# A change to a kernel

A Trainium2 kernel in raw Bass. Each change is traced through the code before it is run; then its result is given, and at the end why.

## The inputs

The reference program's inputs, by name, type and shape:

~~~text
x: float32 [8, 256, 512]
ctx_2048: float32 [8, 256, 512]
L0_xattn_Wq: float32 [256, 256]
L0_xattn_bq: float32 [256]
L0_xattn_Wk: float32 [256, 256]
L0_xattn_bk: float32 [256]
L0_xattn_Wv: float32 [256, 256]
L0_xattn_bv: float32 [256]
L0_xattn_Wo: float32 [256, 256]
L0_xattn_bo: float32 [256]
L0_ffn_rms_weight: float32 [512]
L0_ffn_router_w: float32 [512, 8]
L0_ffn_w_gate: float32 [8, 512, 256]
L0_ffn_w_up: float32 [8, 512, 256]
L0_ffn_w_down: float32 [8, 256, 512]
L0_ffn_sw_gate: float32 [512, 256]
L0_ffn_sw_up: float32 [512, 256]
L0_ffn_sw_down: float32 [256, 512]
~~~

## The kernel

This version passes the check below. Parts that the changes do not touch are left out, as marked.

~~~python
from contextlib import ExitStack
import concourse.bass as bass
from concourse import mybir
ALU = mybir.AluOpType
ACT = mybir.ActivationFunctionType
BF16 = mybir.dt.bfloat16
F32 = mybir.dt.float32
F32R = mybir.dt.float32r
I32 = mybir.dt.int32
AX_X = mybir.AxisListType.X
P = 128
B, C, T = 8, 256, 512
KCH = 16
SCALE = float(KCH) ** -0.5
HALVES = 2 * B
HH = 8
CT = C // P
TT = T // P
# ... lines 19 to 33 left out
FIRST = 3
NBUF = 4
LN_EPS, RMS_EPS = 1e-5, 1e-6
E, F, D = 8, 256, T
FT, DT = F // P, D // P
NTILE = B * C // P
TOPK = 2
BLOCKS = NTILE * TOPK + E - 1
GT = 4
GROUPS = NTILE // GT
STORED = 8
YCUT = 2
DY = D // YCUT
def xattn_ffn_kernel(nc, x, ctxt, wqkv_t, wo_t, bias_cols, rms_w, router_t, gate_up, down,
                     sh_gate_up, sh_down, *outs):
    x_t = x.rearrange("b (o p) t -> b p o t", p=P)
    c_t = ctxt.rearrange("b (o p) t -> b p o t", p=P)
    parts_dram = nc.dram_tensor("parts_dram", [NBUF, 2, PARTS, P, T], F32, kind="Internal").ap()
    den_dram = nc.dram_tensor("den_dram", [HH, T], F32, kind="Internal").ap()
    rec_dram = nc.dram_tensor("rec_dram", [HH, T], F32, kind="Internal").ap()
    num_dram = nc.dram_tensor("num_dram", [HH // GH, GH, KCH, T], F32, kind="Internal").ap()
    h_rows = nc.dram_tensor("h_rows", [NTILE * P + P, D], F32, kind="Internal").ap()
    out_t = [out[0:NTILE * P, :].rearrange("(n p) t -> n p t", p=P) for out in outs]
    rows_dram = nc.dram_tensor("rows_dram", [NBUF, PARTS, HH * TT, P], F32, kind="Internal").ap()
    with ExitStack() as outer:
        def sem(name):
            return outer.enter_context(nc.semaphore(name))
        def sb(name, shape, dt=F32, stack=outer):
# ... lines 62 to 68 stand in the diff
        rs_a = sb("rs_a", [P, B * CT])
        rs_b = sb("rs_b", [P, B * CT])
        rs_c = sb("rs_c", [P, B * CT])
        with ExitStack() as same_place:
            pv_raw = sb("pv_raw", [P, 2, HH // GH, T], F32, same_place)
        act_parts = sb("act_parts", [P, 2 * HH // GH * T], F32R)
        with ExitStack() as same_place:
            attn = sb("attn", [P, 2, CT, T], F32, same_place)
        attn_low = sb("attn_low", [P, 2, CT, T], F32R)
        recip = sb("recip", [P, T])
        den = sb("den", [P, HH * T // P])
        bo_all = sb("bo_all", [P, CT])
        bias = sb("bias", [P, 4, CT])
        bqk, bo_col, bv_col = bias[:, 0:2, :], bias[:, 2, :], bias[:, 3, :]
        w_o = sb("w_o", [P, CT, C])
        warm = sb("warm", [P, 1])
        with ExitStack() as same_place:
            sh_gu = sb("sh_gu", [P, DT, 2 * F], F32, same_place)
        c_high = sb("c_high", [P, 2, CT, T], F32R)
        with ExitStack() as same_place:
# ... lines 89 to 95 stand in the diff
            rows_or_down = sb("rows_or_down", [P, NTILE * D], F32, same_place)
        stacks = sb("stacks", [P, NTILE * D], F32R)
        with ExitStack() as same_place:
            early = sb("early", [P, NTILE * D], F32, same_place)
        down_high = sb("down_high", [P, NTILE * D], F32R)
        front_ps = outer.enter_context(nc.psum_tensor("front_ps", [P, 3, T], F32))
        tr_ps = front_ps[:, 0:2, :]
        lg_ps = front_ps[:, 2, 0:NTILE * E].rearrange("p (t e) -> p t e", e=E)
        h_all = rows_or_down[:, :].rearrange("p (t d) -> p t d", d=D)
        ht_all = early[:, :].rearrange("p (g a t) -> p g a t", a=DT, t=GT * P)
        h_part = sem("h_part")
        h_ready = sem("h_ready")
        h_stored = sem("h_stored")
        h_turned = sem("h_turned")
        ht_ready = sem("ht_ready")
        lg_ready = sem("lg_ready")
        attn_ctx = ExitStack()
        def asb(name, shape, dt=F32):
            return sb(name, shape, dt, attn_ctx)
        def aps(name, shape, dt=F32):
            return attn_ctx.enter_context(nc.psum_tensor(name, shape, dt))
        STACK = PAIRS * T
        taken = {"early": 0}
        def piece(size):
            low = taken["early"]
            taken["early"] = low + size
            return early[:, low:low + size]
        def stack(name, i):
            if i < 2:
                low = STACK * (i + 2 * (name == "k_stack"))
                return stacks[:, low:low + STACK].rearrange("p (h t) -> p h t", t=T)
            return asb(f"{name}{i}", [P, PAIRS, T], F32R)
        q_stack = [stack("q_stack", i) for i in range(NBUF)]
# ... lines 129 to 135 stand in the diff
        xn_low = down_high[:, 2 * CT * T:3 * CT * T].rearrange("p (o t) -> p o t", t=T)
        qk32 = piece(2 * T).rearrange("p (i t) -> p i t", t=T)
        parts = piece(2 * PARTS * T).bitcast(F32R).rearrange("p (i s t) -> p i s t", i=2, t=T)
        v_t = [piece(TT * HH * 32).rearrange("p (s h k) -> p s h k", s=TT, k=32) for i in range(2)]
        v_t += [asb(f"v_t{i}", [P, TT, HH, 32]) for i in range(2, NBUF)]
        probs = asb("probs", [P, 2, 4, T])
        negmax = asb("negmax", [P, 2, HH * TT])
        nm_parts = asb("nm_parts", [HH * TT, PARTS, P], F32R)
        with ExitStack() as same_place:
            w_t = sb("w_t", [P, 3, CT, C], F32, same_place)
        w_low = asb("w_low", [P, 3, CT, C], F32R)
        w_high = asb("w_high", [P, 3, CT, C], F32R)
        smax_ps = front_ps
        st_ps = aps("st_ps", [P, STBUF, T])
        pv_ps = aps("pv_ps", [P, T])
        proj_ps = aps("proj_ps", [P, T])
        ident_ready = sem("ident_ready")
        v_ones = sem("v_ones")
        w_loaded = sem("w_loaded")
        wv_loaded = sem("wv_loaded")
        wo_loaded = sem("wo_loaded")
        b_loaded = sem("b_loaded")
        c_loaded = [sem(f"c_loaded{i}") for i in range(2)]
        x_loaded = [sem(f"x_loaded{b}") for b in range(B)]
# ... lines 160 to 163 left out
        scale_ready = sem("scale_ready")
# ... lines 165 to 168 left out
        attn_high_ready = sem("attn_high_ready")
        attn_split = sem("attn_split")
# ... lines 171 to 177 left out
        low_ready = sem("low_ready")
# ... lines 179 to 188 left out
        nm_parts_ready = sem("nm_parts_ready")
# ... lines 190 to 196 left out
        zeros_ready = sem("zeros_ready")
        dump_cleared = sem("dump_cleared")
# ... lines 199 to 206 left out
        y_ready = sem("y_ready")
# ... lines 208 to 210 left out
        FIRST_UNITS = (2, 4, 8, 10)
# ... lines 212 to 216 left out
        def value_batch(s):
            return s // 2 + 1 if s % 2 == 0 and s // 2 + 1 < B else None
# ... lines 219 to 227 left out
        def turns(n):
            return n + 2
        def values_before(s):
            return 2 * min((s - 1) // 2 + 2, B) if s > 0 else 2
# ... lines 232 to 235 left out
        LAST = CT * (B - 1)
        EARLY = LAST - CT
        count = {"step": 0}
        def out_batch(s):
            return (s - 3) // 2 if s % 2 == 1 and s >= 3 else None
# ... lines 241 to 250 left out
        def den_in(sp, n):
            sp.wait_ge(den_written, 16 * (n + 1))
            sp.dma_start(den[:, :], den_dram.rearrange("h (q r) -> (h q) r", r=HH * T // P)
                         ).then_inc(den_loaded, 16)
        def num_in(sp, n):
            sp.wait_ge(num_written, 16 * GH * (n + 1))
            if n >= 4:
                sp.wait_ge(x1_ready, X1_START + CT * (n // 2 - 1))
            sp.dma_start(attn[:, n // 2 % 2, n % 2, :],
                         num_dram.rearrange("g j k t -> (g j k) t")).then_inc(num_loaded, 16)
        def rec_out(sp, n):
            sp.wait_ge(den_inverted, n + 1)
            sp.wait_ge(attn_ready, ATTN_START + n)
            sp.dma_start(rec_dram.rearrange("h (q r) -> (h q) r", r=HH * T // P), den[:, :]
                         ).then_inc(rec_written, 16)
        def rec_in(sp, n):
            sp.wait_ge(rec_written, 16 * (n + 1))
            sp.dma_start(recip[:, :], rec_dram.rearrange("h (o t) -> h o t", o=1).broadcast_to([HH, KCH, T])
                         ).then_inc(rec_loaded, 16)
        def project_out(pe, b, o, kt, bank):
            if kt == 0 and o == 0:
                pe.wait_ge(attn_ready, ATTN_START + 2 * (b + 1))
                pe.wait_ge(vt_copied, values_before(2 * b + 3))
                pe.wait_ge(nm_parts_ready, turns(min(2 * b + 4, HALVES - 1)))
            if kt == 0 and (b > 0 or o > 0):
                pe.wait_ge(x1_ready, X1_START + 2 * b + o)
            cols = slice(o * P, (o + 1) * P)
# ... lines 278 to 286 stand in the diff
                mm = nc.tensor.matmul(bank, w_o[:, kt, cols], attn[:, b % 2, kt, :],
                                      start=(kt == 0), stop=(kt == CT - 1))
            if kt == CT - 1:
                mm.then_inc(y_ready, 1)
        def chained(dve, ins):
            count["step"] += 1
            ins.then_inc(dve_step, 1)
            dve.wait_ge(dve_step, count["step"])
        def row_stats(dve, lo, hi):
            for b in range(lo // CT, hi // CT):
                dve.wait_ge(x_loaded[b], 16)
                for t in range(CT * b, CT * (b + 1)):
                    last = nc.vector.bn_stats(stats[:, t, :], x_sb[:, t, :])
            chained(dve, last)
        def row_variance(dve, lo, hi, scale=1.0, eps=LN_EPS):
            for t in range(lo, hi):
                last = nc.vector.bn_aggr(mv[:, t, :], stats[:, t, :])
            chained(dve, last)
            chained(dve, nc.vector.tensor_scalar(rs_a[:, lo:hi], mv[:, lo:hi, 1], scale, eps, ALU.mult, ALU.add))
        def rstd_guess(dve, lo, hi):
            chained(dve, nc.vector.tensor_scalar(rs_b[:, lo:hi].bitcast(I32), rs_a[:, lo:hi].bitcast(I32), 1, None,
                                                 ALU.arith_shift_right))
            chained(dve, nc.vector.tensor_scalar(rs_b[:, lo:hi].bitcast(I32), rs_b[:, lo:hi].bitcast(I32), -1.0, float(0x5F3759DF),
                                                 ALU.mult, ALU.add))
        def rstd_step(dve, lo, hi, i, done=None):
            chained(dve, nc.vector.tensor_tensor(rs_c[:, lo:hi], rs_b[:, lo:hi], rs_b[:, lo:hi], ALU.mult))
            chained(dve, nc.vector.scalar_tensor_tensor(out=rs_c[:, lo:hi], in0=rs_c[:, lo:hi], scalar=-0.5, in1=rs_a[:, lo:hi],
                                                        op0=ALU.mult, op1=ALU.mult))
            last = nc.vector.scalar_tensor_tensor(out=(rs_b if i < NEWTON - 1 else rstd)[:, lo:hi], in0=rs_c[:, lo:hi], scalar=1.5,
                                                  in1=rs_b[:, lo:hi], op0=ALU.add, op1=ALU.mult)
            if done is None:
                chained(dve, last)
            else:
                last.then_inc(done, 1)
        def row_rstd(dve, lo, hi):
            rstd_guess(dve, lo, hi)
            for i in range(NEWTON):
                rstd_step(dve, lo, hi, i)
# ... lines 325 to 332 left out
        def divide(eng, n):
            eng.wait_ge(rec_loaded, 16 * (n + 1))
            eng.wait_ge(num_loaded, 16 * (n + 1))
            half = attn[:, n // 2 % 2, n % 2, :]
            eng.tensor_tensor(half, half, recip[:, :], ALU.mult).then_inc(attn_ready, 1)
        def residual(dve, b, o, bank):
            dve.wait_ge(y_ready, 2 * b + o + 1)
# ... lines 340 to 345 left out
        def make_h(dve, t):
            nc.vector.scalar_tensor_tensor(out=h_all[:, t, :], in0=x_sb[:, t, :], scalar=mv[:, t, 0:1], in1=rms_bc[:, :],
                                           op0=ALU.subtract, op1=ALU.mult).then_inc(h_part, 1)
# ... lines 349 to 365 left out
        def logits(pe, t):
            pe.wait_ge(ht_ready, t + 1)
            for a in range(DT):
                mm = nc.tensor.matmul(lg_ps[:, t, :], ht_all[:, t // GT, a, t % GT * P:(t % GT + 1) * P], w_rt[:, a, :],
# ... lines 370 to 374 left out
        def rows_half_out(eng, g):
            eng.wait_ge(nm_parts_ready, g + 1)
# ... lines 377 to 385 left out
        with nc.Block() as block:
            @block.sync
            def _(sp):
# ... lines 389 to 397 left out
                def write_part(n, i):
                    sp.wait_ge(low_ready, 2 * n + i + 1)
                    sp.dma_start(parts_dram[n % NBUF, i].rearrange("s p t -> p s t"),
                                 parts[:, i, :, :].bitcast(F32)).then_inc(parts_written[i], 16)
                def load_stack(n, i):
# ... lines 403 to 407 left out
                    for tile in range(TILES):
                        low, high = HALFP * tile, PAIRS * T * tile
                        both = rows[:, :, high:high + PAIRS * T].rearrange("s k f -> (s k) f")
                        one = rows[0, :, high:high + PAIRS * T]
                        two_at, one_at = (low + KCH, low) if i == 0 else (low, low + 2 * KCH)
                        sp.dma_start(dst[two_at:two_at + 2 * KCH, :, :].rearrange("p h t -> p (h t)").bitcast(F32), both
                                     ).then_inc(stack_loaded[n % NBUF], 16)
                        sp.dma_start(dst[one_at:one_at + KCH, :, :].rearrange("p h t -> p (h t)").bitcast(F32), one
                                     ).then_inc(stack_loaded[n % NBUF], 16)
                def rows_out(n):
                    sp.wait_ge(nm_parts_ready, turns(n))
                    sp.dma_start(rows_dram[n % NBUF].rearrange("s r t -> r s t"),
                                 nm_parts[:, :, :].bitcast(F32)).then_inc(rows_written, 16)
                def rows_in(n):
                    sp.wait_ge(rows_written, 16 * turns(n))
                    by_tile = rows_dram[n % NBUF].rearrange("s (g c j) t -> s c g (j t)", g=GROUPS2, c=TILES)
                    for tile in range(TILES):
                        low = HALFP * tile + SROWS
                        sp.dma_start(q_stack[n % NBUF][low:low + PARTS, :, :].rearrange("p (g h) t -> p g (h t)", g=GROUPS2).bitcast(F32),
                                     by_tile[:, tile, :, :]).then_inc(rows_loaded[n % NBUF], 16)
                for n in range(FIRST):
                    for i in range(2):
                        write_part(n, i)
                    for i in range(2):
                        if n < FIRST - 1:
                            load_stack(n, i)
                sp.wait_ge(first_loaded, 16 * TILES)
                rows_half_out(sp, 1)
                load_stack(FIRST - 1, 0)
# ... lines 437 to 444 stand in the diff
                        numerators_out(sp, s - 1)
                        den_in(sp, s - 1)
                        num_in(sp, s - 1)
                    if proj:
                        write_part(s + 3, 0)
                        load_stack(s + 3, 0)
                        write_part(s + 3, 1)
                    if s + 1 < HALVES:
                        rows_out(s + 1)
                    if s > 0:
                        rec_out(sp, s - 1)
                    if s + 1 < HALVES:
                        rows_in(s + 1)
                    if s > 0:
                        rec_in(sp, s - 1)
# ... lines 460 to 465 stand in the diff
                        sp.dma_start(sh_dn[:, :, :], sh_down).then_inc(shared_loaded, 16)
            @block.gpsimd
            def _(pool):
                for b in range(2):
                    nc.gpsimd.dma_start(c_sb[:, b, :, :], c_t[b]).then_inc(c_loaded[b], 16)
                nc.gpsimd.memset(ident[:, :], 0.0).then_inc(ident_ready, 1)
                pool.wait_ge(ident_ready, 1)
                nc.gpsimd.affine_select(out=ident[:, :], in_=ident[:, :], compare_op=ALU.not_equal, fill=1.0,
                                        base=0, pattern=[[-1, P]], channel_multiplier=1).then_inc(ident_ready, 1)
                pool.wait_ge(ident_ready, 2)
                nc.gpsimd.memset(probs[0:PARTS, 0, :, :], 1.0).then_inc(ones_set, 1)
                for i in range(2):
                    nc.gpsimd.memset(v_t[i][:, :, :, KCH:32], 1.0).then_inc(v_ones, 1)
                def high(n, i):
                    pool.wait_ge(qk32_ready, 2 * n + i + 1)
                    pool.wait_ge(parts_written[i], 16 * n)
                    nc.gpsimd.tensor_copy(parts[:, i, 0, :], qk32[:, i, :]).then_inc(high_ready, 1)
                def low(n, i):
                    pool.wait_ge(high_ready, 2 * n + i + 1)
                    nc.gpsimd.tensor_tensor(parts[:, i, 1, :], qk32[:, i, :], parts[:, i, 0, :].bitcast(F32),
                                            ALU.subtract).then_inc(low_ready, 1)
                def normalize(b):
                    pool.wait_ge(qk_ready, 4 * b)
                    pool.wait_ge(xn_ready, 2)
                    if b >= 4:
                        pool.wait_ge(scale_ready, 1)
                    for ct in range(CT):
                        t = CT * b + ct
                        last = nc.gpsimd.tensor_scalar(xn[:, ct, :], x_sb[:, t, :], mv[:, t, 0:1], rstd[:, t:t + 1],
                                                       ALU.subtract, ALU.mult)
                    last.then_inc(xn_ready, 1)
                def split_xn(b):
                    pool.wait_ge(xn_ready, b + 1)
                    nc.gpsimd.tensor_copy(xn_high[:, :, :], xn).then_inc(xn_high_ready, 1)
                    pool.wait_ge(xn_high_ready, b - 1)
# ... lines 501 to 511 stand in the diff
                    pool.wait_ge(c_high_ready, b - 1)
                    nc.gpsimd.tensor_tensor(c_low[:, b % 2, :, :], c_sb[:, b % 2, :, :], c_high[:, b % 2, :, :].bitcast(F32),
                                            ALU.subtract).then_inc(c_split, 1)
                def split_w(i, lo, hi):
                    nc.gpsimd.tensor_copy(w_high[:, lo:hi, :, :], w_t[:, lo:hi, :, :]).then_inc(w_high_ready, 1)
                    pool.wait_ge(w_high_ready, i + 1)
                    nc.gpsimd.tensor_tensor(w_low[:, lo:hi, :, :], w_t[:, lo:hi, :, :], w_high[:, lo:hi, :, :].bitcast(F32),
                                            ALU.subtract).then_inc(w_split, 1)
                for n in range(FIRST):
                    for i in range(2):
                        if n == FIRST - 1:
                            high(n, i)
                        low(n, i)
# ... lines 525 to 530 stand in the diff
                            low(s + 3, i)
                    b = (s + 4) // 2
                    if s % 2 == 0 and b < B:
                        pool.wait_ge(v_ready, 2 * (b - 1))
                        nc.gpsimd.dma_start(c_sb[:, b % 2, :, :], c_t[b]).then_inc(c_loaded[b % 2], 16)
                        normalize(b)
                        split_xn(b)
                        split_c(b)
                    if s == 0:
                        pool.wait_ge(qk_ready, 2 * (FIRST + 1))
                        split_w(0, 0, 2)
                        pool.wait_ge(v_ready, 2 * 2)
                        split_w(1, 2, 3)
                    if s == 1:
                        pool.wait_ge(wo_loaded, 16)
                        nc.gpsimd.tensor_copy(w_o_high[:, :, :], w_o[:, :, :]).then_inc(wo_high_ready, 1)
# ... lines 547 to 554 stand in the diff
                    if s > 0:
                        divide(pool, s - 1)
                    if s == 1:
                        pool.wait_ge(zeros_ready, 1)
                        nc.gpsimd.dma_start(h_rows[NTILE * P:, :], zeros[:, :]).then_inc(dump_cleared, 16)
                        for i in range(YCUT):
                            nc.gpsimd.dma_start(outs[i][NTILE * P:, :], zeros[:, 0:DY]).then_inc(dump_cleared, 16)
                pool.wait_ge(dump_cleared, 16 * (1 + YCUT))
            @block.scalar
            def _(act):
                def qk_bias(n, i):
# ... lines 566 to 573 stand in the diff
                    act.wait_ge(v_ready, 2 * b + r + 1)
                    if b >= 2:
                        act.wait_ge(pv_done, STEPS * (2 * b - 2))
                    pieces = proj_ps[:, :].rearrange("p (s c h k) -> p s c h k", s=2, c=2, k=KCH)
                    for half in range(2):
                        last = nc.scalar.activation(v_t[(2 * b + half) % NBUF][:, 2 * r:2 * r + 2, :, 0:KCH],
                                                    pieces[:, :, half, :, :], ACT.Copy)
                    last.then_inc(vt_copied, 1)
                act.wait_ge(b_loaded, 16)
                nc.scalar.activation(warm[:, :], bias[:, 0, 0:1], ACT.Exp, scale=0.0).then_inc(warmed, 1)
                act.wait_ge(warmed, 1)
                for n in range(2):
                    qk_bias(n, 0)
                    qk_bias(n, 1)
                v_copy(0, 0)
                v_copy(0, 1)
                act.wait_ge(ones_set, 1)
                for i in range(NBUF):
                    for tile in range(TILES):
                        low = HALFP * tile + SROWS
                        act.dma_start(k_stack[i][low:low + PARTS, :, :].bitcast(F32), probs[0:PARTS, 0, :, :]
                                      ).then_inc(ones_loaded, 16)
                qk_bias(2, 0)
                qk_bias(2, 1)
# ... lines 598 to 606 left out
                for s in range(HALVES):
                    proj = s + 3 < HALVES
                    for u in range(UNITS):
# ... lines 610 to 621 left out
                        if value_batch(s) is not None and u - 2 in late_units(s):
# ... lines 623 to 625 left out
            def _(pe):
                pe.wait_ge(zeros_ready, 1)
                for _ in range(4):
                    nc.tensor.matmul(pv_ps[:, :], zeros[:, 0:P], zeros[:, :], start=True, stop=True)
                pe.wait_ge(w_loaded, 16)
                def filler(bank):
                    nc.tensor.matmul(bank, zeros[:, 0:P], zeros[:, 0:bank.shape[-1]], start=True, stop=True)
                def project_qk(n, i, kts=range(CT)):
                    s = n - 3
                    if i == 0 and 0 in kts:
# ... lines 636 to 640 left out
                        if s >= 0:
                            pe.wait_ge(nm_parts_ready, turns(s))
# ... lines 643 to 648 left out
                    if b < 2:
                        src = c_sb[:, b % 2, :, :] if i == 0 else xn
                        for kt in kts:
                            mm = nc.tensor.matmul(proj_ps[:, :], w_t[:, i, kt, cols], src[:, kt, :],
                                                  start=(kt == 0), stop=(kt == CT - 1))
                    else:
# ... lines 655 to 661 left out
                        for kt in kts:
                            for j, (w, src) in enumerate(((w_high, high), (w_high, low), (w_low, high))):
                                mm = nc.tensor.matmul(proj_ps[:, :], w[:, i, kt, cols], src[:, kt, :],
                                                      start=(kt == 0 and j == 0), stop=(kt == CT - 1 and j == PRODUCTS - 1))
                    if CT - 1 in kts:
                        mm.then_inc(qk_ready, 1)
                def project_v(b, r):
# ... lines 669 to 672 left out
                    else:
                        pe.wait_ge(nm_parts_ready, turns(2 * b - 1))
                    for i in range(2):
# ... lines 676 to 679 left out
                        for kt in range(CT):
                            if b < 2:
                                mm = nc.tensor.matmul(there, c_sb[:, b % 2, kt, here], w_t[:, 2, kt, :],
                                                      start=(kt == 0), stop=(kt == CT - 1))
                            else:
                                for j, (src, w) in enumerate(((c_high, w_high), (c_high, w_low), (c_low, w_high))):
                                    mm = nc.tensor.matmul(there, src[:, b % 2, kt, here], w[:, 2, kt, :],
                                                          start=(kt == 0 and j == 0), stop=(kt == CT - 1 and j == PRODUCTS - 1))
# ... lines 688 to 700 left out
                def turn_first(g):
                    if g == 0:
                        pe.wait_ge(qk32_ready, 2 * FIRST)
                    else:
                        pe.wait_ge(nm_parts_ready, 1)
# ... lines 706 to 751 left out
                for o in range(CT):
                    for kt in range(CT):
                        mm = nc.tensor.matmul(st_ps[:, 0, o:o + 1], w_o[:, kt, o * P:(o + 1) * P], bv_col[:, kt:kt + 1],
                                              start=(kt == 0), stop=(kt == CT - 1))
# ... lines 756 to 759 left out
                for u in range(0, UNITS, TILES):
                    max_pass(0, u)
                    max_pass(0, u + 1)
                    if u in FIRST_UNITS:
                        i, kt = FIRST_UNITS.index(u) // CT, FIRST_UNITS.index(u) % CT
                        project_qk(2, i, (kt,))
# ... lines 766 to 774 left out
                    filler(pv_ps[:, :])
                passed = UNITS + AHEAD
                for s in range(HALVES):
                    for u in range(0, UNITS, TILES):
                        scores(s, u)
                        scores(s, u + 1)
                        while passed < maxima_until(s, u):
                            max_pass(passed // UNITS, passed % UNITS)
                            passed += 1
                        if u % GH == 0 and STEPS * s + u // GH >= 1:
                            pv(STEPS * s + u // GH - 1)
                        if s + 3 < HALVES and u in KQ_UNITS:
                            project_qk(s + 3, KQ_UNITS.index(u))
                        if u == turn_unit(s) and s + 1 < HALVES:
                            turn_max(s + 1)
                        if value_batch(s) is not None and u in late_units(s):
                            project_v(value_batch(s), late_units(s).index(u))
                        if out_batch(s) is not None and u in late_units(s):
                            for kt in range(CT):
                                project_out(pe, out_batch(s), late_units(s).index(u), kt, proj_ps[:, :])
                        if s == 0 and u == 0:
                            filler(pv_ps[:, :])
                        if s == 1 and u in (18, 22, 26, 30):
                            pe.wait_ge(nm_parts_ready, turns(s + 1))
                            filler(proj_ps[:, :])
                        if s == HALVES - 2 and u in (2, 6, 10, 14):
                            pe.wait_ge(x1_ready, X1_START + CT * outputs_before(s))
                            if u > turn_unit(s):
                                pe.wait_ge(nm_parts_ready, turns(s + 1))
                            filler(proj_ps[:, :])
                        e = early_step(s, u)
                        if e == 0:
                            pe.wait_ge(front_loaded, 16 * 2)
                        if e is not None and 1 <= e <= EARLY:
                            turn_h(pe, e - 1)
                        if e is not None and 2 <= e <= EARLY + 1:
                            logits(pe, e - 2)
                pv(STEPS * HALVES - 1)
            @block.vector
            def _(dve):
                def normalize(b):
                    if b > 0:
                        dve.wait_ge(qk_ready, 4 * b)
                    for ct in range(CT):
                        t = CT * b + ct
                        last = nc.vector.tensor_scalar(xn[:, ct, :], x_sb[:, t, :], mv[:, t, 0:1], rstd[:, t:t + 1],
                                                       ALU.subtract, ALU.mult)
                    last.then_inc(xn_ready, 1)
                def high(n, i):
                    dve.wait_ge(qk32_ready, 2 * n + i + 1)
                    if n > 0:
                        dve.wait_ge(parts_written[i], 16 * n)
                    nc.vector.tensor_copy(parts[:, i, 0, :], qk32[:, i, :]).then_inc(high_ready, 1)
                def maxima(n, u):
                    dve.wait_ge(s_ready, UNITS * n + u + 1)
                    if u == 0 and n >= 2:
                        dve.wait_ge(nm_turned, turns(n - 2))
# ... lines 832 to 835 left out
                def max_parts(i, units):
# ... lines 837 to 841 left out
                    nc.vector.tensor_tensor(nm_parts[0:units, 1, :], proj_ps[0:units, 0:P], nm_parts[0:units, 0, :].bitcast(F32),
                                            ALU.subtract).then_inc(nm_parts_ready, 1)
                nc.vector.memset(zeros[:, :], 0.0).then_inc(zeros_ready, 1)
# ... lines 845 to 855 left out
                row_variance(dve, CT, 4 * CT)
                row_rstd(dve, CT, 4 * CT)
                normalize(1)
                for u in range(UNITS):
                    maxima(0, u)
                    if u == 1:
                        dve.wait_ge(bo_ready, 1)
                        nc.vector.tensor_tensor(bo_all[:, :], bo_col[:, :], st_ps[:, 0, 0:CT], ALU.add).then_inc(x1_ready, X1_START)
                    if u == HALF_UNITS + 5:
                        max_parts(0, HALF_UNITS)
                for u in range(AHEAD):
                    maxima(1, u)
                    if u == 1:
                        max_parts(1, HALF_UNITS)
                def row_stats_of(b, o):
                    t = CT * b + o
                    dve.wait_ge(x1_ready, X1_START + t + 1)
                    nc.vector.bn_stats(stats[:, t, :], x_sb[:, t, :]).then_inc(stats_ready, 1)
                found = UNITS + AHEAD
                for s in range(HALVES):
                    for u in range(0, UNITS, TILES):
                        while found < maxima_until(s, u):
                            maxima(found // UNITS, found % UNITS)
                            found += 1
# ... lines 880 to 891 stand in the diff
                            max_parts(s + 2, UNITS)
                        if out_batch(s) is not None and u - 2 in late_units(s):
                            residual(dve, out_batch(s), late_units(s).index(u - 2), proj_ps[:, :])
                        if out_batch(s) is not None and u - 4 in late_units(s):
                            row_stats_of(out_batch(s), late_units(s).index(u - 4))
                        if s == HALVES - 2 and u == 0:
                            dve.wait_ge(stats_ready, EARLY)
                            dve.wait_ge(xn_ready, B)
                            token_variance(dve, 0, EARLY)
                        if s == HALVES - 2 and u == 2:
                            rstd_guess(dve, 0, EARLY)
                        if s == HALVES - 2 and u in (4, 6, 8):
                            rstd_step(dve, 0, EARLY, (u - 4) // 2)
                        e = early_step(s, u)
                        if e == 0:
                            dve.wait_ge(front_loaded, 16 * 2)
                            dve.wait_ge(st_ready, UNITS * (HALVES - 2))
                            dve.wait_ge(pv_done, STEPS * (HALVES - 2))
                            dve.wait_ge(qk_ready, 2 * HALVES)
                            dve.wait_ge(v_ready, 2 * B)
                            dve.wait_ge(low_ready, 2 * HALVES)
                            for i in range(2):
                                dve.wait_ge(parts_written[i], 16 * HALVES)
                        if e is not None and e < EARLY:
                            make_h(dve, e)
                        if e is not None and 1 <= e <= EARLY:
# ... lines 918 to 920 left out
        token_ctx = ExitStack()
        def tsb(name, shape, dt=F32):
            return sb(name, shape, dt, token_ctx)
# ... lines 924 to 928 left out
        w_dn_high = down_high[:, :].rearrange("p (e a d) -> p e a d", e=E, a=FT)
        silu_g = attn[:, 0, :, :]
        sh_act = pv_raw
        act_gu = zeros[:, 0:F]
# ... lines 933 to 936 left out
        h_t = attn[:, 1, :, :].rearrange("p r (a t) -> p r a t", a=DT)
# ... lines 938 to 959 left out
        free = rows_or_down[:, KEPT * FT * D:].bitcast(BF16)
# ... lines 961 to 964 left out
        before = tsb("before", [P, P], BF16)
        ones_bf = tsb("ones_bf", [P, P], BF16)
        cnt_all = tps("cnt_all", [P, D])
# ... lines 968 to 1003 left out
        y_added = [sem(f"y_added{i}") for i in range(YCUT)]
# ... lines 1005 to 1007 left out
        with nc.Block() as block:
            @block.sync
            def _(sp):
# ... lines 1011 to 1021 left out
                def store_base(t):
                    sp.wait_ge(shared_added, t + 1)
                    for i in range(YCUT):
# ... lines 1025 to 1033 left out
                sp.wait_ge(base_first, 16 * YCUT * 2 * RING)
                sp.wait_ge(base_rest, 16 * YCUT * (NTILE - 2 * RING))
            @block.gpsimd
            def _(pool):
# ... lines 1038 to 1053 left out
                pool.wait_ge(base_first, 16 * YCUT * 2 * RING)
                for k in range(RING):
                    gather(k)
                pool.wait_ge(dump_cleared, 16 * (1 + YCUT))
                pool.wait_ge(base_rest, 16 * YCUT * (NTILE - 2 * RING))
                for k in range(BLOCKS):
                    pool.wait_ge(y_copied, k + 1)
                    for i in range(YCUT):
# ... lines 1062 to 1068 left out
                for i in range(YCUT):
                    pool.wait_ge(y_added[i], 16 * BLOCKS)
            @block.scalar
            def _(act):
# ... lines 1073 to 1100 left out
                def y_copy(k):
                    act.wait_ge(dn_ready, k + 1)
                    if k >= RING:
                        for i in range(YCUT):
# ... lines 1105 to 1108 left out
                act.wait_ge(base_first, 16 * YCUT * 2 * RING)
# ... lines 1110 to 1123 left out
            def _(pe):
# ... lines 1125 to 1147 left out
                def out_last(o):
                    pe.wait_ge(ht_ready, EARLY + 1 + o)
                    for kt in range(CT):
                        project_out(pe, B - 1, o, kt, tr_ps[:, o, :])
# ... lines 1152 to 1203 left out
                def down(k, expert):
# ... lines 1205 to 1209 left out
                    for a in range(FT):
                        for i, (act, w) in enumerate(((act_high, w_dn_high), (act_high, w_dn_low), (act_low, w_dn_high))):
# ... lines 1212 to 1249 left out
            def _(dve):
# ... lines 1251 to 1276 left out
                for o in range(CT):
                    residual(dve, B - 1, o, tr_ps[:, o, :])
# ... lines 1279 to 1286 left out
                def by_expert(ap):
                    return ap.rearrange("p (t o) -> p t o", o=1).broadcast_to([P, NTILE, E])
                def by_tile(ap):
                    return ap.rearrange("p (o e) -> p o e", o=1).broadcast_to([P, NTILE, E])
# ... lines 1291 to 1305 left out
                V.tensor_tensor(small[:, 2, :], small[:, 1, :], small[:, 0, :], ALU.subtract).then_inc(gap_ready, 1)
# ... lines 1307 to 1309 left out
                for s in (1, 2, 4, 8):
                    V.tensor_copy(dst[:, 0:s, :], src[:, 0:s, :])
                    chained(dve, V.tensor_tensor(dst[:, s:NTILE, :], src[:, s:NTILE, :], src[:, 0:NTILE - s, :], ALU.add))
                    src, dst = dst, (PB if dst is PA else PA)
# ... lines 1314 to 1316 left out
                chained(dve, V.tensor_tensor(blk[:, 0:NTILE, :],
                                             total.rearrange("p (o e) -> p o e", o=1).broadcast_to([P, NTILE, E]),
                                             blk_e[:, 0:NTILE].rearrange("p (t o) -> p t o", o=1).broadcast_to([P, NTILE, E]),
# ... lines 1320 to 1324 left out
                for s in (1, 2, 4):
                    V.tensor_copy(dst[:, 0:s], src[:, 0:s])
                    chained(dve, V.tensor_tensor(dst[:, s:E], src[:, s:E], src[:, 0:E - s], ALU.add))
                    src, dst = dst, (spare if dst is na else na)
                ends, first = src, dst
                chained(dve, V.tensor_tensor(first, ends, nb, ALU.subtract))
                chained(dve, V.tensor_scalar(first, first, float(P), None, ALU.mult))
                chained(dve, V.tensor_tensor(POS, run, TOT, ALU.subtract))
                chained(dve, V.tensor_tensor(POS, POS, by_tile(first), ALU.add))
                chained(dve, V.tensor_tensor(POS, POS, cnt_ps[:, 0, :, :], ALU.add))
                for c, m in enumerate((M1, M2)):
                    chained(dve, V.tensor_tensor(LG, m, POS, ALU.mult))
                    chained(dve, V.tensor_reduce(small[:, 8 + c, :], LG, AX_X, ALU.add))
                def by_slot(ap, n):
                    return ap.rearrange("p (s o) -> p s o", o=1).broadcast_to([P, SLOTS, n])
# ... lines 1340 to 1344 left out
                for c in range(TOPK):
                    done = V.tensor_tensor(slot_i[:, 3, c * NTILE:(c + 1) * NTILE], ids_i[:, 0:NTILE],
                                           slot_i[:, 2, c * NTILE:(c + 1) * NTILE], ALU.subtract)
# ... lines 1348 to 1358 left out
                chained(dve, V.tensor_tensor(wf[:, 1, :], wf[:, 0, :], vals[:, :, 2], ALU.subtract))
                chained(dve, V.tensor_copy(vals[:, :, 3], wf[:, 1, :]))
                chained(dve, V.tensor_tensor(vals[:, :, 4], wf[:, 1, :], vals[:, :, 3], ALU.subtract))
                dve.wait_ge(h_stored, 16 * NTILE)
                dve.wait_ge(h_turned, NTILE)
                chained(dve, V.tensor_tensor(is_block, iota_bf[:, 0:BLOCKS].rearrange("p (o k) -> p o k", o=1).broadcast_to([P, SLOTS, BLOCKS]),
# ... lines 1365 to 1372 left out
                V.tensor_tensor(in_part, iota_bf[:, :].rearrange("p (o q) -> p o q", o=1).broadcast_to([P, SLOTS, P]),
                                by_slot(place[:, 0, :], P), ALU.is_equal).then_inc(places_ready, 1)
                chained(dve, V.tensor_tensor(blk[:, 0:BLOCKS, 0:E - 1],
                                             iota[:, 0:BLOCKS].rearrange("p (t o) -> p t o", o=1).broadcast_to([P, BLOCKS, E - 1]),
                                             ends[:, 0:E - 1].rearrange("p (o e) -> p o e", o=1).broadcast_to([P, BLOCKS, E - 1]),
# ... lines 1378 to 1391 left out
                def split_down(e):
                    dve.wait_ge(wdn_high, e + 1)
                    V.tensor_tensor(w_dn_low[:, e, :, :], w_dn[:, e, :, :], w_dn_high[:, e, :, :].bitcast(F32),
                                    ALU.subtract).then_inc(wdn_low, 1)
# ... lines 1396 to 1398 left out
                def turn_copy(k):
# ... lines 1400 to 1404 left out
                    V.tensor_tensor(act_low, at_ps[:, :, :], act_high.bitcast(F32), ALU.subtract).then_inc(actT_ready, 1)
# ... lines 1406 to 1414 left out
def kernel(**inputs):
# ... lines 1416 to 1418 left out
    def turned(w):
        return np.asarray(w).T.reshape(CT, P, C).transpose(1, 0, 2)
# ... lines 1421 to 1423 left out
    def column(b):
        return np.asarray(b).reshape(CT, P).T
# ... lines 1426 to 1437 left out
    laid["rms_w"] = inputs["L0_ffn_rms_weight"]
    laid["router_t"] = by_row(inputs["L0_ffn_router_w"])
# ... lines 1440 to 1449 left out
    for i in range(YCUT):
        args.append(nc.dram_tensor(f"out_{i}", (B * C + P, DY), F32, kind="ExternalOutput").ap())
    xattn_ffn_kernel(nc, *args)
    r = run_bass_kernel_spmd(nc, [arrays], core_ids=[0])
    return np.concatenate([r.results[0][f"out_{i}"][:B * C] for i in range(YCUT)], axis=-1).reshape(B, C, T)
~~~

## The check

Each version is built for the chip and then run in the instruction-level simulator with its race detector on. The run must end, and the outputs must be finite and agree with the reference within bounds. A version can fail by a data race, a semaphore race, a deadlock, NaN or inf, wrong values, a read of memory that it has not written, or a refusal by the build. The simulator fills memory that was never written with NaN and refuses most reads of bytes that still belong to an earlier tile. The race detector takes semaphore waits and drains, with what follows from them, as order. Queue order serves between TensorE's matmuls and transposes, except in the row-tile case below; on another engine it does not order a compute instruction's write after an earlier compute instruction's read, whatever the distance. It also counts as data races, when nothing orders them, two engines on one PSUM bank and 32-partition quadrant, reads included; two matmuls from different row tiles of one tiling mode into one bank and quadrant; and two Pool instructions in which different Q7 cores both read or both write the same 16 partitions, the cores being counted from each operand's start partition. A wait on an engine's compute instruction covers its earlier compute instructions. Most reads of SBUF or PSUM bytes last written under another tensor's name are refused, padding included.

## Change 1, to the kernel above

~~~diff
--- before.py
+++ after.py
@@ -62,7 +62,9 @@
             return stack.enter_context(nc.sbuf_tensor(name, shape, dt))
         x_sb = sb("x_sb", [P, B * CT, T])
         ident = sb("ident", [P, P])
-        zeros = sb("zeros", [P, D])
+        with ExitStack() as same_place:
+            zeros = sb("zeros", [P, D], F32, same_place)
+        attn_high = [sb("attn_high0", [P, T], F32R)]
         stats = sb("stats", [P, B * CT, 6])
         mv = sb("mv", [P, B * CT, 2])
         rstd = sb("rstd", [P, B * CT])
@@ -89,7 +91,9 @@
             sh_dn = sb("sh_dn", [P, FT, D], F32, same_place)
         xn_high = sb("xn_high", [P, CT, T], F32R)
         w_rt = sb("w_rt", [P, DT, E])
-        rms_bc = sb("rms_bc", [P, D])
+        with ExitStack() as same_place:
+            rms_bc = sb("rms_bc", [P, D], F32, same_place)
+        attn_high += [sb("attn_high1", [P, T], F32R)]
         front_loaded = sem("front_loaded")
         shared_loaded = sem("shared_loaded")
         with ExitStack() as same_place:
@@ -129,7 +133,6 @@
         k_stack = [stack("k_stack", i) for i in range(NBUF)]
         c_sb = piece(2 * CT * T).rearrange("p (i o t) -> p i o t", i=2, t=T)
         xn = piece(CT * T).rearrange("p (o t) -> p o t", t=T)
-        attn_high = down_high[:, 3 * CT * T:3 * CT * T + 2 * T].rearrange("p (i t) -> p i t", t=T)
         w_o_high = asb("w_o_high", [P, CT, C], F32R)
         w_o_low = asb("w_o_low", [P, CT, C], F32R)
         c_low = down_high[:, 0:2 * CT * T].rearrange("p (i o t) -> p i o t", i=2, t=T)
@@ -278,9 +281,9 @@
             if b < B - 2:
                 if kt == 0 and o == 0:
                     pe.wait_ge(wo_split, 1)
-                    pe.wait_ge(attn_split, b + 1)
-                for j, (w, a) in enumerate(((w_o_high, attn_high[:, kt, :]), (w_o_high, attn_low[:, b % 2, kt, :]),
-                                            (w_o_low, attn_high[:, kt, :]))):
+                    pe.wait_ge(attn_split, CT * (b + 1))
+                for j, (w, a) in enumerate(((w_o_high, attn_high[kt][:, :]), (w_o_high, attn_low[:, b % 2, kt, :]),
+                                            (w_o_low, attn_high[kt][:, :]))):
                     mm = nc.tensor.matmul(bank, w[:, kt, cols], a, start=(kt == 0 and j == 0),
                                           stop=(kt == CT - 1 and j == PRODUCTS - 1))
             else:
@@ -437,8 +440,6 @@
                 rows_half_in(sp, 1, rows_loaded[0])
                 load_stack(FIRST - 1, 1)
                 load_x(4, B)
-                sp.dma_start(rms_bc[:, :], rms_w.rearrange("(o d) -> o d", o=1).broadcast_to([P, D])).then_inc(front_loaded, 16)
-                sp.dma_start(w_rt[:, :, :], router_t).then_inc(front_loaded, 16)
                 for s in range(HALVES):
                     proj = s + 3 < HALVES
                     if s > 0:
@@ -460,6 +461,9 @@
                     if proj:
                         load_stack(s + 3, 1)
                     if s == HALVES - 3:
+                        sp.wait_ge(y_ready, CT * (B - 2))
+                        sp.dma_start(rms_bc[:, :], rms_w.rearrange("(o d) -> o d", o=1).broadcast_to([P, D])).then_inc(front_loaded, 16)
+                        sp.dma_start(w_rt[:, :, :], router_t).then_inc(front_loaded, 16)
                         sp.wait_ge(qk_ready, 2 * HALVES)
                         sp.wait_ge(v_ready, 2 * B)
                         sp.dma_start(sh_gu[:, :, :], sh_gate_up).then_inc(shared_loaded, 16)
@@ -501,11 +505,17 @@
                     nc.gpsimd.tensor_tensor(xn_low, xn, xn_high[:, :, :].bitcast(F32), ALU.subtract).then_inc(xn_split, 1)
                 def split_attn(b):
                     pool.wait_ge(attn_ready, ATTN_START + 2 * (b + 1))
-                    pool.wait_ge(low_ready, 2 * min(2 * b + 7, HALVES))
-                    nc.gpsimd.tensor_copy(attn_high[:, :, :], attn[:, b % 2, :, :]).then_inc(attn_high_ready, 1)
-                    pool.wait_ge(attn_high_ready, b + 1)
-                    nc.gpsimd.tensor_tensor(attn_low[:, b % 2, :, :], attn[:, b % 2, :, :], attn_high[:, :, :].bitcast(F32),
-                                            ALU.subtract).then_inc(attn_split, 1)
+                    if b == 0:
+                        pool.wait_ge(dump_cleared, 16 * (1 + YCUT))
+                        pool.wait_ge(nm_parts_ready, turns(3))
+                    else:
+                        pool.wait_ge(y_ready, CT * b)
+                    for kt in range(CT):
+                        half = attn[:, b % 2, kt, :]
+                        nc.gpsimd.tensor_copy(attn_high[kt][:, :], half).then_inc(attn_high_ready, 1)
+                        pool.wait_ge(attn_high_ready, CT * b + kt + 1)
+                        nc.gpsimd.tensor_tensor(attn_low[:, b % 2, kt, :], half, attn_high[kt][:, :].bitcast(F32),
+                                                ALU.subtract).then_inc(attn_split, 1)
                 def split_c(b):
                     pool.wait_ge(c_loaded[b % 2], 16 * (b // 2 + 1))
                     nc.gpsimd.tensor_copy(c_high[:, b % 2, :, :], c_sb[:, b % 2, :, :]).then_inc(c_high_ready, 1)
@@ -525,6 +535,8 @@
                 for i in range(2, NBUF):
                     nc.gpsimd.memset(v_t[i][:, :, :, KCH:32], 1.0).then_inc(v_ones, 1)
                 for s in range(HALVES):
+                    if out_batch(s) is not None and out_batch(s) < B - 2:
+                        split_attn(out_batch(s))
                     if s + 3 < HALVES:
                         for i in range(2):
                             high(s + 3, i)
@@ -547,8 +559,6 @@
                         pool.wait_ge(wo_high_ready, 1)
                         nc.gpsimd.tensor_tensor(w_o_low[:, :, :], w_o[:, :, :], w_o_high[:, :, :].bitcast(F32),
                                                 ALU.subtract).then_inc(wo_split, 1)
-                    if out_batch(s) is not None and out_batch(s) < B - 2:
-                        split_attn(out_batch(s))
                     if s == HALVES - 1:
                         for t in range(STORED):
                             store_h(pool, t)
@@ -566,8 +576,6 @@
                     act.wait_ge(qk_ready, 2 * n + i + 1)
                     if n > 0:
                         act.wait_ge(low_ready, 2 * n + i - 1)
-                    if i == 0 and n >= FIRST + 1 and out_batch(n - 4) is not None:
-                        act.wait_ge(y_ready, CT * (out_batch(n - 4) + 1))
                     nc.scalar.activation(qk32[:, i, :], proj_ps[:, :], ACT.Identity,
                                          bias=bqk[:, i, n % 2:n % 2 + 1]).then_inc(qk32_ready, 1)
                 def v_copy(b, r):
@@ -880,12 +888,12 @@
                         if s in (1, 2) and u in (16, 24):
                             t = 4 * CT + 2 * CT * (s - 1) + (u - 16) // 4
                             row_stats(dve, t, t + CT)
-                        if s == 3 and u == 14:
+                        if s == 3 and u == 20:
                             row_variance(dve, 4 * CT, B * CT)
-                        if s == 3 and u == 16:
+                        if s == 3 and u == 22:
                             rstd_guess(dve, 4 * CT, B * CT)
-                        if s == 3 and u in (20, 22, 24):
-                            rstd_step(dve, 4 * CT, B * CT, (u - 20) // 2, scale_ready if u == 24 else None)
+                        if s == 3 and u in (24, 26, 28):
+                            rstd_step(dve, 4 * CT, B * CT, (u - 24) // 2, scale_ready if u == 28 else None)
                         if u == 10 and s > 0:
                             invert(dve, s - 1)
                         if u == turn_unit(s) + 2 and s + 1 < HALVES:
~~~

### Trace

1. The hunks, in order.
- H1: `zeros` goes into a `same_place` stack; `attn_high0` [P, T] F32R follows and takes the same bytes.
- H2: `rms_bc` likewise shares its bytes with `attn_high1`.
- H3: the `attn_high` view of `down_high` is removed.
- H4: `project_out` waits `attn_split >= CT*(b+1)` and reads `attn_high[kt]`.
- H5, H6: the loads of `rms_bc` and `w_rt` (`front_loaded`) move to `s == 13`, behind `y_ready >= 12`.
- H7: `split_attn` works per `kt`; the `low_ready` wait goes; waits on `dump_cleared`, `nm_parts_ready`, `y_ready` come.
- H8, H9: `split_attn` moves to the top of Pool's trip `s`.
- H10: `qk_bias` loses its `y_ready` wait; it reads `proj_ps`.
- H11: the DVE statistics at `s == 3` move to u = 20..28, with `scale_ready`.

2. H1, H2, shapes. D = T = 512, so `zeros`, `rms_bc` and both new tensors are 2048 bytes a partition and the total is unchanged. Pool writing an F32R SBUF tile with `tensor_copy` and reading it by `bitcast(F32)` touches no PSUM. The operands are legal.

3. H4, H7, counts. `out_batch(s)` is b at s = 2b+3, and the split runs for b = 0..5. Each call adds 2 to `attn_high_ready` and 2 to `attn_split`. For b=0 Pool waits 1, 2 and PE waits 2; for b=3, 7, 8 and 8; for b=5, 11, 12 and 12. One engine increments each, so the counts agree.

4. H8, is `attn_ready` met at the top of s? `split_attn(b)` needs `ATTN_START + 2(b+1)`. `divide(pool, s-1)` ends trip s. At the top of s=3 divides 0 and 1 are issued, giving +2. At s=13 divides 0..11 give +12 = 2·6. No self-deadlock arises.

5. H7, overwrite of `attn_high` for b ≥ 1. PE's reads for batch b-1 end with `y_ready` = 2b, and `pool.wait_ge(y_ready, CT * b)` waits for that. Pool's own earlier read in the subtract incremented `attn_split`, on which PE waited before those matmuls, so the order follows through. PE gave 2b during its trip 2b+1, two trips earlier, needing nothing from Pool's trip 2b+3. Closed.

6. H1, first write over `zeros` at b=0. The readers are Pool's three DMAs at s=1, PE's four matmuls at the start of its program and PE's fillers. `dump_cleared >= 48` is the full count of the three DMAs, issued earlier on the same queue. The fillers at s=1 (u = 18..30) precede, in PE order, `turn_max(3)` at s=2. `turns(3)` = 5 increments of `nm_parts_ready`: `max_parts(0)`, `(1)`, then `max_parts(s+2)` at s = 0, 1, 2. The fifth reads the `proj_ps` that PE's turn at s=2 wrote; its wait on that turn is left out. With it the early fillers are ordered before Pool's write, and no cycle through Pool's s=3 shows.

7. Are `zeros` read after s=3? PE has `if s == HALVES - 2 and u in (2, 6, 10, 14): ... filler(proj_ps[:, :])`, and `filler` is `matmul(bank, zeros[:, 0:P], zeros[:, 0:bank.shape[-1]], ...)`. The diff leaves this block alone. At s=14, u=2 it reads the tensor `zeros`. The last writer of those bytes is `tensor_copy(attn_high[0][:, :], half)` from `split_attn(5)` at s=13, under the name `attn_high0`. No printed line writes `zeros` again after DVE's single `memset`. That write is ordered before the filler: PE waited `attn_split >= 12` in `project_out(5)` at s=13. So the read is not a race; it is a read of bytes last written under another tensor's name.

8. Does `same_place` sharing already carry such reads in the passing code? `project_out` for b < 6 reads `attn_low[:, b%2]`, written under that name; `attn_low` is allocated after `attn` is released, so it shares bytes with `attn`. `split_attn` writes `attn_low[:, b%2, kt]` over the half it reads, and PE then reads it as `attn_low`. Later `num_in` rewrites under `attn` before `divide` reads `attn`. Also `w_t` is read by name only for b < 2, before `split_w` writes `w_low`, and `project_out` for b ≥ 6 reads `attn` unsplit. Each printed case reads under the name last written. The filler at s=14 breaks this, and the check refuses such a read on every schedule.

9. H7, the `attn_low` write per kt. It replaces half kt only, after the copy of that half has completed (`attn_high_ready`). The other half is untouched until its own trip. Closed.

10. H2, H6, `rms_bc`. PE's last read of `attn_high1` is in `project_out(5, o=1)`, which brings `y_ready` to 12, and SP waits for 12 before the load. `make_h` reads `rms_bc` after `front_loaded >= 32`, so under the name just written. Can the new SP wait close a cycle? At s=13 `proj` is false, and SP has already issued the `s-1` DMAs, `rows_out(14)` and `rows_in(14)`. PE's `project_out(5)` needs `attn_split` 12, `vt_copied`, `turns(14)` and `x1_ready`, none from SP after that point. `early_step` is left out; DVE's `e == 0` waits on `st_ready >= UNITS*14`, which puts its use at the end of s=13 or later, and the load can be issued once `late_units(13)` are passed. No cycle shows in the printed lines.

11. H10, the removed wait. `qk_bias(n, 0)` reads `proj_ps` after `qk_ready`, so it follows PE's `project_qk(n, 0)` of trip n-3, which follows `project_out` of trip n-4 in PE order; `y_ready` of that batch is thereby implied for `proj_ps`. DVE's `residual` read of `proj_ps` is not covered by `y_ready` in the first place, and PE's guard for it is in left-out lines. The wait also kept `qk32`/`parts` apart from the old `attn_high`: `down_high` shares bytes with `early`, offset 3072..4096 elements being `piece` after `c_sb` (2048) and `xn` (1024), which is `qk32`. With H3 that overlap is gone, which also frees the dropped `low_ready` wait. Closed.

12. H11, `scale_ready`. Pool needs it in `normalize(4)` at s=4; DVE gives it at s=3, u=28. `UNITS` is left out, but PE uses u=30 at s=1, so u=28 is reached. `row_variance` at u=20 follows the `row_stats` of s = 1, 2, each `chained`. DVE at s=3, u ≤ 28 may wait in `residual(0)` on `y_ready`, which needs only `split_attn(0)` at the top of Pool's s=3. No cycle.

13. Later use: `act_gu = zeros[:, 0:F]` in the token block; its writer is left out, and it comes after s=14 in any case.

14. Weighing. Counts, races and waits in steps 3 to 6 and 9 to 12 close on printed lines or implied order, with step 6 leaning on one unseen wait. The fault certain on every schedule is step 7: the filler at s=14, u=2 reads `zeros` whose bytes were last written as `attn_high0`. The version is expected to be stopped there as a read of another tensor's data.

Verdict before the run: it reads memory that it has not written, or goes out of bounds (chance of passing: 6 in 100).

### Result

The version read memory that it had not written, or went out of bounds.

~~~text
RuntimeError: Attempt to read data for sbuf tensor zeros (id: 8) accessed memory that's potentially conflicting with
  - attn_high0 (line 62, 
~~~

## Trying a fix

Step 7 names this fault: the message's refused tensor is `zeros`, read by the filler from `s == HALVES - 2`, and `attn_high0` is the name that wrote its bytes; the rest is cut. Fresh zeros after `project_out(5)`, with a wait before the filler, also serve likely later readers.

~~~diff
--- before.py
+++ after.py
@@ -538,4 +538,7 @@
                     if out_batch(s) is not None and out_batch(s) < B - 2:
                         split_attn(out_batch(s))
+                    if s == HALVES - 2:
+                        pool.wait_ge(y_ready, CT * (B - 2))
+                        nc.gpsimd.memset(zeros[:, :], 0.0).then_inc(zeros_ready, 1)
                     if s + 3 < HALVES:
                         for i in range(2):
@@ -807,4 +810,5 @@
                             filler(proj_ps[:, :])
                         if s == HALVES - 2 and u in (2, 6, 10, 14):
+                            pe.wait_ge(zeros_ready, 2)
                             pe.wait_ge(x1_ready, X1_START + CT * outputs_before(s))
                             if u > turn_unit(s):
~~~

`y_ready >= 12` puts the `memset` after PE's last read of `attn_high0`, and `zeros_ready >= 2` puts the fillers after the `memset`. Pool reaches trip 14 through `divide(12)`, which seems to need nothing from PE's trip 14, so no cycle shows. The second increment follows Pool's own wait for the first. The main risk is a left-out reader of `zeros` between trips 3 and 14, or a second fault in the moved waits. Chance of passing: 77 in 100.

The patched version passed the check.

The run confirms that the patched version passes the check; it was not run on a chip. It cures the fault: `zeros` holds zeros under its own name when the trip-14 fillers read it, and the sharing of bytes stays. It costs one `memset`, and ties those fillers to Pool's trip 14. "Likely later readers" is a guess at left-out lines, and no run tested a hunk alone.

## Why change 1 failed

The check's rule decides the case: most reads of SBUF or PSUM bytes last written under another tensor's name are refused, and the filler's read of `zeros` is one of them. Before the change `zeros` had bytes of its own, so one `memset` served every later filler. Once the bytes are shared, a fresh write under the old name must be ordered between the last write under the new name and the next old-name read.

On a chip (not run), the filler would multiply attention values into `proj_ps`. The printed projections into that bank begin with `start=True`, which overwrites by the Trainium skill's page "PSUM — Partial Sum Buffer", so likely only the checker objects. Other users of `proj_ps` and `zeros` stand in left-out lines.

The trace in hindsight. Step 7 decided it, and step 8 set it against the naming rule. One clause of step 8 is too wide: `w_t` is also read by name in `split_w` itself, and `split_w(1, 2, 3)` reads `w_t[:, 2:3]` after `split_w(0, 0, 2)` has written `w_low[:, 0:2]`. Those are other bytes, so the step's conclusion stands.

Step 12 is too narrow where it says that `y_ready` for batch 0 needs only `split_attn(0)`. The printed `project_out` also waits on `attn_ready`, `vt_copied`, `wo_split` and `nm_parts_ready` at `turns(4)`, which is 6. By step 6's count DVE itself gives that sixth increment, in its own trip 3. The step needed the order of that `max_parts` before `residual(0)`, which hangs on the left-out `turn_unit` and `late_units`. Step 11 also names `parts`, but that piece begins at element 4096 of `early`, past the old `attn_high`; only `qk32` overlapped it.

Several steps rested on left-out lines: step 4 took `divide` as the giver of `attn_ready` with `ATTN_START` unseen, step 6 needed the unseen wait in `max_parts`, step 10 guessed the placing of `early_step`, step 11 left PE's guard on `proj_ps` unseen, and step 12 inferred `UNITS`. The patched version keeps all those lines and passes, so for the simulator no fault came of them. Step 13's doubt on `act_gu` is not separated by the runs, since the added `memset` precedes it.

To carry over. When a change lets a new tensor share the bytes of an existing one, list every read of either name to the end of the kernel, filler matmuls included. Check for each read that the bytes it reads were last written under the name it uses, and that this write is ordered before the read. An old-name write that comes before the new name's write, as DVE's `memset` did here, does not serve a read that comes after it.
